# A change to a kernel

A Trainium2 kernel in raw Bass. Each change is traced through the code before it is run; then its result is given, and at the end why.

## The inputs

From the reference program:

~~~python
kernel_name = 'mk_seq_postln_d1_jaxref_r8_e687d2'
_drawn_inputs = setup_inputs
def setup_inputs(seed: int=0):
    np.random.seed(seed)
    _w = jnp.asarray
    def _L0_attn_setup():
        import jax, jax.numpy as jnp
        import numpy as np
        DIM = 128
        HEADS = 16
        HEAD_DIM = DIM // HEADS
        FEAT = 32
        B, N = (4, 512)
        def _elu1(x):
            return jnp.where(x > 0, x + 1.0, jnp.exp(x))
        key = jax.random.key(seed)
        k_x, k_qkv, k_proj, k_wo, k_bo = jax.random.split(key, 5)
        x = jax.random.normal(k_x, (B, N, DIM), dtype=jnp.float32)
        w_qkv = jax.random.normal(k_qkv, (DIM, 3 * DIM), dtype=jnp.float32) * (1.0 / np.sqrt(DIM))
        proj_matrix = jax.random.normal(k_proj, (HEADS, HEAD_DIM, FEAT), dtype=jnp.float32) * (1.0 / np.sqrt(HEAD_DIM))
        w_out = jax.random.normal(k_wo, (DIM, DIM), dtype=jnp.float32) * (1.0 / np.sqrt(DIM))
        b_out = jax.random.normal(k_bo, (DIM,), dtype=jnp.float32) * 0.01
        return {'x': x, 'w_qkv': w_qkv, 'proj_matrix': proj_matrix, 'w_out': w_out, 'b_out': b_out}
    _L0_attn_in = _L0_attn_setup()
    def _L0_ffn_setup():
        import jax, jax.numpy as jnp
        import numpy as np
        B, S, H, F, E = (4, 256, 128, 512, 8)
        key = jax.random.key(seed)
        ks = jax.random.split(key, 8)
        s = 1.0 / np.sqrt(H)
        sf = 1.0 / np.sqrt(F)
        return {'x': jax.random.normal(ks[0], (B, S, H), jnp.float32), 'wr': jax.random.uniform(ks[1], (H, E), jnp.float32, -s, s), 'br': jax.random.uniform(ks[2], (E,), jnp.float32, -s, s), 'w1': jax.random.uniform(ks[3], (E, H, F), jnp.float32, -s, s), 'b1': jax.random.uniform(ks[4], (E, F), jnp.float32, -s, s), 'w2': jax.random.uniform(ks[5], (E, F, H), jnp.float32, -sf, sf), 'b2': jax.random.uniform(ks[6], (E, H), jnp.float32, -sf, sf)}
    _L0_ffn_in = _L0_ffn_setup()
    _d = {'L0_attn_x': _L0_attn_in['x'], 'L0_attn_w_qkv': _L0_attn_in['w_qkv'], 'L0_attn_proj_matrix': _L0_attn_in['proj_matrix'], 'L0_attn_w_out': _L0_attn_in['w_out'], 'L0_attn_b_out': _L0_attn_in['b_out'], 'L0_ffn_wr': _L0_ffn_in['wr'], 'L0_ffn_br': _L0_ffn_in['br'], 'L0_ffn_w1': _L0_ffn_in['w1'], 'L0_ffn_b1': _L0_ffn_in['b1'], 'L0_ffn_w2': _L0_ffn_in['w2'], 'L0_ffn_b2': _L0_ffn_in['b2']}
    _x0 = _d['L0_attn_x']
    _d['L0_attn_x'] = jax.random.normal(jax.random.fold_in(jax.random.key(seed), 1), (4, 1024, 128), dtype=_x0.dtype)
    del _x0
    return _d
def setup_inputs(seed=0):
    import zlib
    import numpy as np
    out = dict(_drawn_inputs(seed))
    spreads = {}
    factors = {'L0_ffn_b1': 3.144}
    for name, (base, spread) in spreads.items():
        noise = np.random.default_rng([zlib.crc32(name.encode()), seed]).standard_normal(out[name].shape)
        drawn = base * np.exp(spread * noise) if base else spread * noise
        out[name] = jnp.asarray(drawn.astype(out[name].dtype))
    for name, factor in factors.items():
        out[name] = (out[name] * factor).astype(out[name].dtype)
    return out
~~~

## The kernel

This version passes the check below. Parts that the changes do not touch are left out, as marked.

~~~python
from contextlib import ExitStack
import concourse.bass as bass
from concourse import mybir
F32 = mybir.dt.float32
F32R = mybir.dt.float32r
BF16 = mybir.dt.bfloat16
I32 = mybir.dt.int32
ALU = mybir.AluOpType
ACT = mybir.ActivationFunctionType
AX = mybir.AxisListType
ENG = mybir.EngineType
P = 128
LN_EPS = 1e-5
DEN_EPS = 1e-8
def build(nc, x, w_qkv, proj, w_out, b_out, wr, br, w1, b1, w2, b2, out):
    B, N, D = x.shape
# ... lines 17 to 21 left out
    G = T // GT
# ... lines 23 to 37 left out
    with ctx:
        def sb(name, shape, dt=F32):
            return ctx.enter_context(nc.sbuf_tensor(name, shape, dt))
        def sem(name):
            return ctx.enter_context(nc.semaphore(name))
        pair = [ctx.enter_context(nc.psum_tensor(f"pair{i}", [P, 1024], F32)) for i in range(3)]
        bank = [pair[i // 2][:, (i % 2) * 512:(i % 2 + 1) * 512] for i in range(6)]
        bank += [ctx.enter_context(nc.psum_tensor(f"bank{i}", [P, 512], F32)) for i in range(6, 8)]
        ident = sb("ident", [P, P])
        before = sb("before", [P, P], BF16)
# ... lines 48 to 55 left out
        mean_of = sb("mean_of", [P, P])
        wr_mid = sb("wr_mid", [P, E])
        woutT = sb("woutT", [P, P])
        bout_col = sb("bout_col", [P, 1])
        bout_score = sb("bout_score", [P, E])
        block_mask = sb("block_mask", [P, 2 * D])
        ones_kv = sb("ones_kv", [P, CD])
        den_eps = sb("den_eps", [P, 1])
        zero = sb("zero", [P, 1])
        minus_one = sb("minus_one", [P, 1])
        share = sb("share", [P, 1], BF16)
        wout_sb = sb("wout_sb", [P, D + E])
        bout_sb = sb("bout_sb", [P, D])
        wr_sb = sb("wr_sb", [P, E])
        br_sb = sb("br_sb", [P, E])
        WB = 6
        w1_slot = sb("w1_slot", [P, WB, FF])
        WX = FF + D + FC
        w2_sb = sb("w2_sb", [P, E * WX])
# ... lines 75 to 80 stand in the diff
        x_all = sb("x_all", [P, T, D])
        xT_all = sb("xT_all", [P, 2, T * P], F32R)
        KB = 4
        kfeat = sb("kfeat", [P, KB, NF])
        VB = 2 * GT
        ksum = sb("ksum", [P, 2, NF])
        vals = sb("vals", [P, VB, D + E])
        x_score = sb("x_score", [P, T, E])
        kvT = sb("kvT", [P, 2 * D])
        kv_diag = sb("kv_diag", [P, B * 2 * D])
        QB = 4
        XR = 4
        qexp = sb("qexp", [P, QB, 512])
        qfeat = sb("qfeat", [P, 2, C, 512])
        den_inv = sb("den_inv", [P, 2, 512])
        newton = sb("newton", [P, 512])
        attnT = sb("attnT", [P, 2, GT * P])
        res = sb("res", [P, 2, GT, D])
        stats = sb("stats", [P, GT, 6])
# ... lines 100 to 170 left out
        zeroed = sem("zeroed")
# ... lines 172 to 195 left out
        kv_pre = sem("kv_pre")
        k_exp = sem("k_exp")
        k_min = sem("k_min")
        k_neg = sem("k_neg")
        k_done = sem("k_done")
        v_ready = sem("v_ready")
        kv_added = sem("kv_added")
        ksum_ready = sem("ksum_ready")
        ksum_added = sem("ksum_added")
        kvT_kept = sem("kvT_kept")
        kvT_turned = sem("kvT_turned")
        kv_kept = sem("kv_kept")
        xb_done = sem("xb_done")
        q_pre = sem("q_pre")
        q_exp = sem("q_exp")
        q_done = sem("q_done")
        den_pre = sem("den_pre")
        attn_pre = sem("attn_pre")
        log_ready = sem("log_ready")
        inv_ready = sem("inv_ready")
        newton_ready = sem("newton_ready")
        rden_ready = sem("rden_ready")
        attnT_ready = sem("attnT_ready")
        out_pre = sem("out_pre")
        res_ready = sem("res_ready")
        stats_ready = sem("stats_ready")
        mv_ready = sem("mv_ready")
        ve_ready = sem("ve_ready")
        rstd_ready = sem("rstd_ready")
        shift_ready = sem("shift_ready")
        number_ready = sem("number_ready")
        x1_ready = sem("x1_ready")
        mid_ready = sem("mid_ready")
        scaled_ready = sem("scaled_ready")
        score_ready = sem("score_ready")
        top_ready = sem("top_ready")
        is_top_ready = sem("is_top_ready")
        tops_counted = sem("tops_counted")
        onehot_ready = sem("onehot_ready")
        rank_pre = sem("rank_pre")
        row_ready = sem("row_ready")
        pick_ready = sem("pick_ready")
        next_ready = sem("next_ready")
        dest_ready = sem("dest_ready")
# ... lines 240 to 262 left out
        def reach(eng, s, count):
            if not isinstance(count, int) or count > 0:
                eng.wait_ge(s, count)
# ... lines 266 to 277 left out
                    last = nc.tensor.matmul(out[:, to], weights[:, w, :], moving[:, m, of], start=(start and w + m == 0), stop=(w == 1))
            return last
        HALF = NF // 2
        UT, UB = T // 2, TB // 2
        def pair_sums(u):
            return u - (u + 1) // UB if u > 0 else 0
        def summed(u):
            return u % UB < UB - 1
        kv_spans = [(slice(0, HALF), slice(0, HALF)), (slice(512, 512 + HALF + D + E), slice(HALF, NF + D + E))]
        keys = [pair[i][:, :].rearrange("p (a f) -> p a f", a=2)[:, :, 0:HALF] for i in range(3)]
        values = [pair[i][:, 512 + HALF:512 + HALF + D + E] for i in range(3)]
        kvT_part = [pair[i][:, HALF:512] for i in range(3)]
        kv_bank, xT_bank = bank[6], bank[7]
        def kvT_pair(b):
            return ((b + 1) * TB + 4) % 3 if b < B - 1 else 2
        kexp = qexp
        hT = qfeat[:, 0, 2:4, :]
        q_bank = [bank[7], bank[0], bank[1], bank[2]]
        num_bank, den_bank = bank[3], bank[6]
        o_tiles = pair[2][:, :].rearrange("p (a f) -> p a f", a=2)[:, :, 0:2 * (D + E)].rearrange("p a (i f) -> p a i f", i=2)
# ... lines 298 to 303 stand in the diff
        BATCHES = [range(0, 6), range(29, 32), range(32, 34), range(34, 37)]
        ROOTS = [range(t, t + 4) for t in range(6, 26, 4)] + [range(26, 29)]
        ROOT_OF = {t: n for n, tiles in enumerate(ROOTS) for t in tiles}
        ROOT_STEPS = 12
        ROOT_FROM = {tiles[-1] + 1 + i: (n, 4 * i) for n, tiles in enumerate(ROOTS) for i in range(ROOT_STEPS // 4)}
        ALONE = BATCHES[-1][-1] + 1
        assert ALONE == NT - 2
        LAST_OF = {tiles[-1]: j for j, tiles in enumerate(BATCHES)}
        BATCH_OF = {t: j for j, tiles in enumerate(BATCHES) for t in tiles}
        LAST_ROWS = len(BATCHES[-1])
        MOST_ROWS = max(len(tiles) for tiles in BATCHES)
        NORMALISED_IN = {s: (s - 6,) for s in range(6, 28)}
        NORMALISED_IN |= {28: (22, 23), 29: (24,), 30: (25,), 31: (26,), 32: (27, 28), 33: (29, 30), 34: (31,), 35: (32, 33)}
        POWER_BEFORE = {27: 1, 30: 2, 34: 3}
        assert MOST_ROWS <= 6
        assert sorted(t for tiles in NORMALISED_IN.values() for t in tiles) == list(range(ALONE - LAST_ROWS))
        assert all(BATCHES[BATCH_OF[t]][-1] <= s if t in BATCH_OF else ROOTS[ROOT_OF[t]][-1] + 3 <= s
                   for s, tiles in NORMALISED_IN.items() for t in tiles)
        def row_slot(t):
            return xs[:, t, :] if t < XS else xs_more[:, t - XS, :]
        block = ctx.enter_context(nc.Block(no_gpsimd_drain=True))
        @block.sync
        def _(sp):
# ... lines 327 to 352 left out
            def load_rows(t):
                reach(sp, xs_turned, t - XS + 1)
                at = offset(sp, ENG.SP, row_tab, t, E * CAP - P)
                sp.dma_start(row_slot(t), sorted_rows[bass.ds(at, P), :]).then_inc(xs_loaded[t % XS], 16)
            def load_weights(t):
                reach(sp, hid_pre, t - WB + 1)
# ... lines 359 to 385 left out
            for t in range(NB, NT):
                load_rows(t)
                if t + 2 < NT:
                    load_weights(t + 2)
            sp.wait_ge(stored, 16 * NT)
        @block.gpsimd
        def _(pool):
            g_ = nc.gpsimd
            g_.memset(ones_bf[:, :], 1.0)
            g_.memset(share[:, :], 1.0 / P).then_inc(ones_ready, 1)
            g_.memset(ident[:, :], 1.0).then_inc(zeroed, 1)
            g_.memset(head_mask[:, :], 1.0).then_inc(zeroed, 1)
            g_.memset(mean_of[:, :], 1.0 / D)
            g_.memset(zero[:, :], 0.0)
            g_.memset(minus_one[:, :], -1.0)
            g_.memset(den_eps[:, :], DEN_EPS)
            g_.memset(ln_eps[:, :], LN_EPS)
            pool.wait_ge(zeroed, 2)
            g_.affine_select(out=ident[:, :], in_=ident[:, :], compare_op=ALU.is_equal, fill=0.0, base=0,
# ... lines 405 to 411 stand in the diff
                             pattern=[[HD, H]], channel_multiplier=-1).then_inc(mask_ready, 1)
            g_.memset(ones_kv[:, :], 1.0)
            g_.memset(onehot[:, :, :], 0.0)
            g_.memset(minus_half[:, :], -0.5)
            g_.memset(same_tile[:, :, :], 1.0).then_inc(zeroed, 1)
            g_.memset(ones_e[:, :], 1.0)
            g_.memset(tiles_end[:, :], 0.0)
            g_.memset(second_end[:, :], float(NA))
            pool.wait_ge(zeroed, 6)
            g_.memset(same_tile[:, :, 0:1], 0.0)
            g_.affine_select(out=before[:, :], in_=before[:, :], compare_op=ALU.is_gt, fill=0.0, base=0,
                             pattern=[[1, P]], channel_multiplier=-1)
            g_.affine_select(out=block_mask[:, :], in_=block_mask[:, :], compare_op=ALU.is_ge, fill=0.0, base=0,
                             pattern=[[0, 2 * C], [-F, HC], [0, HD]], channel_multiplier=1).then_inc(zeroed, 1)
            pool.wait_ge(zeroed, 7)
            g_.affine_select(out=block_mask[:, :], in_=block_mask[:, :], compare_op=ALU.is_ge, fill=0.0, base=F - 1,
                             pattern=[[0, 2 * C], [F, HC], [0, HD]], channel_multiplier=-1)
            g_.iota(region[:, :], pattern=[[CAP, E]], base=0, channel_multiplier=0, allow_small_or_imprecise_dtypes=True)
            g_.iota(next_row[:, :], pattern=[[CAP, E]], base=0, channel_multiplier=0, allow_small_or_imprecise_dtypes=True)
            g_.iota(tile_no[:, :], pattern=[[1, NT]], base=0, channel_multiplier=0, allow_small_or_imprecise_dtypes=True)
            g_.iota(region_up[:, :], pattern=[[CAP, E]], base=1 - P, channel_multiplier=0,
                    allow_small_or_imprecise_dtypes=True).then_inc(pool_consts, 1)
            g_.memset(pad_rows[:, :, :], 0.0).then_inc(zeroed, 1)
            pool.wait_ge(zeroed, 8)
            g_.iota(pad_rows[:, :, D:D + 1].bitcast(I32), pattern=[[0, PR], [0, 1]], base=NO_TOKEN, channel_multiplier=0).then_inc(pads_ready, 1)
            g_.memset(x1[:, :, :, :], 0.0).then_inc(zeroed, 1)
            def residual_base(g):
                tiles = slice(g * GT, (g + 1) * GT)
                pool.wait_ge(x_turned, (g + 1) * GT)
                g_.tensor_tensor(x_all[:, tiles, :], x_all[:, tiles, :],
                                 bout_sb[:, :].unsqueeze(1).to_broadcast([P, GT, D]), ALU.add).then_inc(xb_done, 1)
            def score_base(g):
                tiles = slice(g * GT, (g + 1) * GT)
                at = g * GT % VB
                pool.wait_ge(v_ready, (g + 1) * GT)
                pool.wait_ge(wout_ready, 2)
                g_.tensor_tensor(x_score[:, tiles, :], vals[:, at:at + GT, D:D + E],
                                 bout_score[:, :].unsqueeze(1).to_broadcast([P, GT, E]), ALU.add).then_inc(xw_ready, 1)
            def inverse_deviation(g):
                par = g % 2
# ... lines 452 to 457 stand in the diff
                    pool.wait_ge(zeroed, 9)
                if g >= XR:
                    pool.wait_ge(scattered[ring], 16 * GT * (g // XR))
                g_.iota(x1[:, ring, :, D:D + 1].bitcast(I32), pattern=[[P, GT], [0, 1]], base=g * GT * P,
                        channel_multiplier=1).then_inc(number_ready, 1)
            def scatter(g, tiles):
                ring = g % XR
                pool.wait_ge(dest_ready, g + 1)
                pool.wait_ge(number_ready, g + 1)
                if g == 0:
                    pool.wait_ge(prefilled, 16 * NPF)
                for i in tiles:
                    pool.wait_ge(x1_ready, GT * g + i + 1)
                    g_.indirect_dma_start(out=sorted_rows, out_offset=bass.IndirectOffsetOnAxis(ap=dest[:, ring, i:i + 1], axis=0),
                                          in_=x1[:, ring, i, :], in_offset=None).then_inc(scattered[ring], 16)
# ... lines 473 to 478 stand in the diff
                    inverse_deviation(s - 2)
                    token_numbers(s - 2)
            last_token = pool.to_reg(B * N - 1)
            def inverse_deviations(j):
                at = slice(BATCHES[j][0], BATCHES[j][-1] + 1)
                pool.wait_ge(ve3_ready, j + 1)
                g_.tensor_tensor(rstd3[:, at], ve3[:, at], minus_half[:, 0:len(BATCHES[j])], ALU.pow).then_inc(rstd3_ready, 1)
            kept = [0]
            def keep_apart():
                reach(pool, apart_set, kept[0])
                g_.memset(apart[:, :], 0.0).then_inc(apart_set, 1)
                kept[0] += 1
            def store(t):
                pool.wait_ge(y_ready, t + 1)
                g_.indirect_dma_start(out=out_rows, out_offset=bass.IndirectOffsetOnAxis(ap=row_slot(t)[:, D:D + 1].bitcast(I32), axis=0),
                                      in_=row_slot(t)[:, 0:D], in_offset=None, bounds_check=last_token,
                                      oob_is_err=False).then_inc(stored, 16)
                if t < 10:
                    keep_apart()
            def pair_sum(u):
                n = pair_sums(u)
                pool.wait_ge(k_done, 2 * u + 2)
                reach(pool, ksum_added, n - 1)
# ... lines 502 to 531 left out
        def _(pe):
# ... lines 533 to 550 left out
            def turn_group(g):
                pe.wait_ge(x_loaded[g], 16)
                reach(pe, xT_low, g)
                for i in range(GT):
                    nc.tensor.transpose(xT_bank[:, i * P:(i + 1) * P], x_all[:, g * GT + i, :], ident[:, :]).then_inc(x_turned, 1)
            def keys_values(t):
# ... lines 557 to 563 left out
                reach(pe, k_done, t - 2)
                reach(pe, v_ready, t - 2)
# ... lines 566 to 575 left out
            def add_kv(t):
# ... lines 577 to 579 left out
                if t % TB == 0:
                    reach(pe, kvT_kept, b)
# ... lines 582 to 605 left out
            def q_chunk(g, k):
                n = g * C + k
                reach(pe, q_done, n - QB + 1)
                if n in (1, 2):
                    pe.wait_ge(k_done, T - 1)
                    pe.wait_ge(v_ready, T - 1)
                mm(q_bank[n % QB][:, :], ones_bf[:, :], share[:, :].to_broadcast([P, 512]), start=True, stop=False)
                product(q_bank[n % QB], wq_part[:, :, k * P:(k + 1) * P], xT_all[:, :, g * 512:(g + 1) * 512],
                        [(slice(0, 512), slice(0, 512))], start=False).then_inc(q_pre, 1)
# ... lines 615 to 617 left out
            for u in range(UT + 3):
                if u == UT + 2:
                    q_chunk(0, 2)
# ... lines 621 to 629 left out
                if 0 <= u - 1 < UT:
                    if u == UT:
                        q_chunk(0, 0)
                    add_kv(2 * u - 2)
                    if (u - 1) % UB:
                        add_pair_sum(u - 2)
                    if u == UT:
                        q_chunk(0, 1)
                    add_kv(2 * u - 1)
            def attend_half(g, a, out, done):
                b = g * GT // TB
                for k in range(C):
                    heads = slice(k * CD, (k + 1) * CD)
                    at = (b * 2 + a) * D + k * CD
                    last = mm(out[heads, :], kv_diag[:, at:at + CD], qfeat[:, g % 2, k, :], start=True, stop=True, skip_group_check=True)
                last.then_inc(done, 1)
            def denominators(g):
                pe.wait_ge(q_done, C * (g + 1))
                pe.wait_ge(kv_kept, B)
                reach(pe, newton_ready, g)
                attend_half(g, 1, den_bank, den_pre)
            def numerators(g):
                reach(pe, attnT_ready, g)
                attend_half(g, 0, num_bank, attn_pre)
            def stay_awake(n, out):
                for _ in range(n):
                    mm(out, ones_bf[:, :], share[:, :].to_broadcast([P, 512]), start=True, stop=True)
            def project(g):
                pe.wait_ge(attnT_ready, g + 1)
                reach(pe, res_ready, g)
                reach(pe, mid_ready, g)
                for i in range(GT):
                    last = mm(o_tiles[:, i // 2, i % 2, :], attnT[:, g % 2, i * P:(i + 1) * P], wout_sb[:, :],
                              start=True, stop=True)
                last.then_inc(out_pre, 1)
            def ranks(g):
                pe.wait_ge(onehot_ready, g + 1)
                reach(pe, next_ready, g)
                reach(pe, row_ready, g)
                if g < G - 3:
                    pe.wait_ge(mid_ready, g + 2)
                mm(rank_slots(g), before[:, :], onehot[:, :, :].rearrange("p i e -> p (i e)"), start=True, stop=False)
                for i in range(GT):
                    last = mm(rank_slots(g)[:, (i + 1) * E:(GT + 1) * E], ones_bf[:, :],
                              onehot[:, i:i + 1, :].to_broadcast([P, GT - i, E]), start=False, stop=(i == GT - 1))
                last.then_inc(rank_pre, 1)
            def group_step(s):
                if 0 < s < G:
# ... lines 678 to 689 stand in the diff
            w_at = {}
            def weights_of(t):
                w_at[t] = offset(pe, ENG.PE, w_tab, t, (E - 1) * WX)
                if t == 0:
                    pe.wait_ge(ffn_in, 16 * (FC + 1))
            def turn(t):
                pe.wait_ge(xs_loaded[t % XS], 16 * (t // XS + 1))
                reach(pe, xsT_ready, t)
                nc.tensor.transpose(xs_bank[:, 0:P], row_slot(t)[:, 0:D], ident[:, :]).then_inc(xs_turned, 1)
            def up(t):
                pe.wait_ge(xsT_ready, t + 1)
                pe.wait_ge(w1_loaded[t % WB], 16 * (t // WB + 1))
                reach(pe, hT_ready, FC * (t - 1))
                for k in range(FC):
                    last = mm(h_bank[t % 2][:, k * P:(k + 1) * P], w1_slot[:, t % WB, k * P:(k + 1) * P], xsT[:, t % 2, :],
                              start=True, stop=True)
                last.then_inc(hid_pre, 1)
            def down(t):
                if t == 0:
                    pe.wait_ge(attnT_ready, G)
# ... lines 710 to 712 left out
                reach(pe, yx_ready, t - 3)
# ... lines 714 to 763 left out
        def _(act):
            a_ = nc.scalar
            a_.preload_act_table_set("natural_log_exp_and_others")
            act.wait_ge(w_turned, 2)
            a_.copy(wT[:, :, :].rearrange("p a b -> p (a b)"), bank[0][:, 0:2 * P]).then_inc(w_turn_kept, 1)
            act.wait_ge(ident_ready, 1)
            a_.copy(wkv_part[:, 0, NF:NF + D], wqkv_sb[:, 2 * D:3 * D]).then_inc(w_high, 1)
            def high_weights(part, of):
                a_.copy(part[:, 0, 0:NF], of).then_inc(w_high, 1)
            act.wait_ge(w_feat_pre, 1)
            high_weights(wkv_part, bank[2][:, :])
            def keep_xT(g):
                act.wait_ge(x_turned, (g + 1) * GT)
                a_.copy(xT_all[:, 0, g * 512:(g + 1) * 512], xT_bank[:, :]).then_inc(xT_high, 1)
            def exp_keys(t):
                act.wait_ge(kv_pre, t + 1)
                reach(act, k_done, t - 2)
                e = kexp[:, t % 3, :].rearrange("p (a f) -> p a f", a=2)
                if t % 2:
                    a_.activation(e, keys[t % 3], ACT.Relu, bias=zero[:, :], scale=-1.0).then_inc(k_neg, 1)
                    act.wait_ge(k_neg, t // 2 + 1)
                    a_.activation(kexp[:, t % 3, :], kexp[:, t % 3, :], ACT.Exp, bias=zero[:, :], scale=-1.0).then_inc(k_exp, 1)
                else:
                    a_.activation(e, keys[t % 3], ACT.Exp).then_inc(k_exp, 1)
            def keep_values(t):
# ... lines 789 to 791 left out
                a_.copy(vals[:, t % VB, :], values[t % 3]).then_inc(v_ready, 1)
            def keep_kvT(b):
                act.wait_ge(kv_added, (b + 1) * TB)
                reach(act, kvT_turned, b)
                a_.copy(kvT[:, :], kv_bank[:, 0:2 * P]).then_inc(kvT_kept, 1)
            def exp_q(g, k):
                n = g * C + k
                act.wait_ge(q_pre, n + 1)
                reach(act, q_done, n - QB + 1)
                if n in (0, 2, 3):
                    act.wait_ge(k_done, (T - 2, 0, T - 1, T)[n])
                a_.activation(qexp[:, (n + 2) % QB, :], q_bank[n % QB][:, :], ACT.Exp, bias=minus_one[:, :]).then_inc(q_exp, 1)
            keep_xT(0)
            act.wait_ge(w_feat_pre, 2)
            high_weights(wq_part, bank[5][:, :])
            act.wait_ge(wout_turned, 1)
            a_.copy(woutT[:, :], bank[4][:, 0:P]).then_inc(woutT_ready, 1)
            for u in range(UT + 2):
                if u == UT + 1:
                    exp_q(0, 0)
                    exp_q(0, 1)
                if u > UB and u % UB == 1:
                    keep_kvT(u // UB - 1)
                if 0 <= u < UT:
                    for t in (2 * u, 2 * u + 1):
                        exp_keys(t)
                        keep_values(t)
                if u % 2 == 0 and u // 2 + 1 < G:
                    keep_xT(u // 2 + 1)
# ... lines 821 to 826 stand in the diff
            def layer_norm(g, tiles=range(GT)):
                par = g % 2
                act.wait_ge(shift_ready, g + 1)
                act.wait_ge(number_ready, g + 1)
                for i in tiles:
                    a_.activation(x1[:, g % XR, i, 0:D], res[:, par, i, :], ACT.Identity,
                                  bias=shift[:, par, i:i + 1], scale=rstd[:, par, i:i + 1]).then_inc(x1_ready, 1)
            def group_step(s):
                if 0 < s < G:
                    exp_q(s, 0)
                    exp_q(s, 1)
                if s < G:
                    exp_q(s, 2)
                if 0 <= s - 3 < G:
                    layer_norm(s - 3)
                if 0 <= s - 1 < G:
                    inverse(s - 1)
                if s < G:
                    exp_q(s, 3)
            w_at = {}
            def keep_rows(t):
                act.wait_ge(xs_turned, t + 1)
                reach(act, hid_pre, t - 1)
                a_.copy(xsT[:, t % 2, :], xs_bank[:, 0:P]).then_inc(xsT_ready, 1)
                w_at[t] = offset(act, ENG.Activation, w_tab, t, (E - 1) * WX)
            def gelu(t):
                if t == 0:
                    act.wait_ge(b1_ready, 1)
                    act.wait_ge(attn_pre, G)
                reach(act, y_pre, t - 1)
                act.wait_ge(hid_pre, t + 1)
                for k in range(FC):
                    a_.activation(hT[:, t % 2, k * P:(k + 1) * P], h_bank[t % 2][:, k * P:(k + 1) * P], ACT.Gelu,
                                  bias=w2_sb[:, bass.ds(w_at[t] + (FF + D + k), 1)]).then_inc(hT_ready, 1)
            def tile_step(s):
                if s + 2 < NT:
                    keep_rows(s + 2)
                if s + 1 < NT:
                    gelu(s + 1)
# ... lines 866 to 868 left out
            a_.preload_act_table_set("gelu_and_others")
# ... lines 870 to 886 left out
            a_.preload_act_table_set("natural_log_exp_and_others")
            def inverse_deviation(n, tiles):
                at = slice(tiles[0] - ALONE, tiles[-1] + 1 - ALONE)
                act.wait_ge(mv3_ready, tiles[-1] + 1)
                a_.activation(log3[:, at], mv3[:, tiles[0]:tiles[-1] + 1, 1], ACT.Ln, bias=ln_eps[:, :]).then_inc(log3_ready, 1)
                act.wait_ge(log3_ready, n + 1)
                a_.activation(inv3[:, at], log3[:, at], ACT.Exp, bias=zero[:, :], scale=-0.5).then_inc(inv3_ready, 1)
# ... lines 894 to 896 left out
        def _(dve):
# ... lines 898 to 900 left out
            v.tensor_tensor(proj_diag[:, :, :], proj_sb[:, :].unsqueeze(1).to_broadcast([P, H, F]),
                            head_mask[:, :].unsqueeze(2).to_broadcast([P, H, F]), ALU.mult).then_inc(proj_ready, 1)
            dve.wait_ge(w_high, 1)
            v.tensor_tensor(wkv_part[:, 1, NF:NF + D], wqkv_sb[:, 2 * D:3 * D], wkv_part[:, 0, NF:NF + D].bitcast(F32),
                            ALU.subtract).then_inc(w_low, 1)
            def low_weights(part, of):
                v.tensor_tensor(part[:, 1, 0:NF], of, part[:, 0, 0:NF].bitcast(F32), ALU.subtract).then_inc(w_low, 1)
# ... lines 908 to 910 left out
            v.tensor_tensor(wr_mid[:, :], wr_sb[:, :], bank[3][:, 0:E], ALU.subtract).then_inc(wr_mid_ready, 1)
# ... lines 912 to 914 left out
            v.tensor_tensor(wkv_part[:, 1, NF + D:NF + D + E], wr_mid[:, :], wkv_part[:, 0, NF + D:NF + D + E].bitcast(F32),
                            ALU.subtract).then_inc(wr_low, 1)
            def low_part(g):
                cols = slice(g * 512, (g + 1) * 512)
                dve.wait_ge(xT_high, g + 1)
                v.tensor_tensor(xT_all[:, 1, cols], xT_bank[:, :], xT_all[:, 0, cols].bitcast(F32),
                                ALU.subtract).then_inc(xT_low, 1)
            def features(t):
# ... lines 923 to 930 left out
                reach(dve, kv_added, t - KB + 1)
# ... lines 932 to 938 left out
            def keep_kv(b):
                dve.wait_ge(kvT_turned, b + 1)
                v.tensor_tensor(kv_diag[:, b * 2 * D:(b + 1) * 2 * D], kvT_part[kvT_pair(b)], block_mask[:, :],
                                ALU.mult).then_inc(kv_kept, 1)
# ... lines 943 to 957 left out
                    low_part(u // 2 + 1)
            def q_features(g, k):
                n = g * C + k
                dve.wait_ge(q_exp, n + 1)
                reach(dve, attn_pre, g - 1)
                v.scalar_tensor_tensor(qfeat[:, g % 2, k, :], q_bank[n % QB][:, :], 1.0, qexp[:, (n + 2) % QB, :],
                                       ALU.max, ALU.min).then_inc(q_done, 1)
            q_features(0, 0)
            q_features(0, 1)
            keep_kv(B - 1)
            def newton_first(g):
                dve.wait_ge(inv_ready, g + 1)
                v.scalar_tensor_tensor(newton[:, :], den_bank[:, :], DEN_EPS, den_inv[:, g % 2, :],
                                       ALU.add, ALU.mult).then_inc(newton_ready, 1)
            def newton_second(g):
                dve.wait_ge(newton_ready, g + 1)
                v.scalar_tensor_tensor(newton[:, :], newton[:, :], 2.0, den_inv[:, g % 2, :],
                                       ALU.subtract, ALU.mult).then_inc(rden_ready, 1)
            def normalise(g):
# ... lines 977 to 984 stand in the diff
                reach(dve, x1_ready, GT * (g - 1))
                v.tensor_tensor(res[:, g % 2, :, :].rearrange("p (a i) d -> p a i d", a=2), o_tiles[:, :, :, 0:D],
                                x_all[:, g * GT:(g + 1) * GT, :].rearrange("p (a i) d -> p a i d", a=2), ALU.add).then_inc(res_ready, 1)
            def add_x_score(g):
                dve.wait_ge(xw_ready, g + 1)
                v.tensor_tensor(mid_score[:, g % 2, :, :].rearrange("p (a i) d -> p a i d", a=2), o_tiles[:, :, :, D:D + E],
                                x_score[:, g * GT:(g + 1) * GT, :].rearrange("p (a i) d -> p a i d", a=2),
                                ALU.add).then_inc(mid_ready, 1)
            def statistics(g, i):
                dve.wait_ge(res_ready, g + 1)
                v.bn_stats(stats[:, i, :], res[:, g % 2, i, :]).then_inc(stats_ready, 1)
            def moments(g, i):
                dve.wait_ge(stats_ready, GT * g + i + 1)
                v.bn_aggr(mean_var[:, g % 2, i, :], stats[:, i, :]).then_inc(mv_ready, 1)
            def add_epsilon(g):
                dve.wait_ge(mv_ready, GT * (g + 1))
                v.tensor_scalar(var_eps[:, g % 2, :], mean_var[:, g % 2, :, 1], LN_EPS, None, ALU.add).then_inc(ve_ready, 1)
            def shift_of(g):
                par = g % 2
                dve.wait_ge(rstd_ready, g + 1)
                reach(dve, x1_ready, GT * (g - 1))
                v.scalar_tensor_tensor(shift[:, par, :], mean_var[:, par, :, 0], -1.0, rstd[:, par, :],
                                       ALU.mult, ALU.mult).then_inc(shift_ready, 1)
            def scale_scores(g):
# ... lines 1009 to 1011 left out
                v.tensor_tensor(scaled[:, :, :], mid_score[:, par, :, :], rstd[:, par, :].unsqueeze(2).to_broadcast([P, GT, E]),
                                ALU.mult).then_inc(scaled_ready, 1)
# ... lines 1014 to 1024 left out
            def count_best(g):
                dve.wait_ge(is_top_ready, g + 1)
                v.tensor_tensor_scan(tops_so_far[:, :, :].rearrange("p i e -> p (i e)"),
                                     same_tile[:, :, :].rearrange("p i e -> p (i e)"),
                                     is_top[:, :, :].rearrange("p i e -> p (i e)"), 0.0, ALU.mult, ALU.add).then_inc(tops_counted, 1)
            def choose(g):
                dve.wait_ge(tops_counted, g + 1)
                reach(dve, rank_pre, g)
                v.scalar_tensor_tensor(onehot[:, 0:GT, :], tops_so_far[:, :, :], 1.0, is_top[:, :, :],
                                       ALU.is_equal, ALU.mult).then_inc(onehot_ready, 1)
            def counts(g):
                return rank_slots(g).rearrange("p (i e) -> p i e", e=E)
            def row_numbers(g):
                dve.wait_ge(rank_pre, g + 1)
                reach(dve, next_ready, g)
                v.tensor_tensor(row_of[:, :, :], counts(g)[:, 0:GT, :], next_row[:, :].unsqueeze(1).to_broadcast([P, GT, E]),
                                ALU.add).then_inc(row_ready, 1)
            def next_rows(g):
                dve.wait_ge(row_ready, g + 1)
                v.tensor_tensor(next_row[:, :], counts(g)[:, GT, :], next_row[:, :], ALU.add).then_inc(next_ready, 1)
            def pick_rows(g):
                v.tensor_tensor(row_pick[:, :, :], row_of[:, :, :], onehot[:, 0:GT, :], ALU.mult).then_inc(pick_ready, 1)
            def rows(g):
                ring = g % XR
                dve.wait_ge(pick_ready, g + 1)
                if g >= XR:
                    dve.wait_ge(scattered[ring], 16 * GT * (g // XR))
                with nc.allow_low_precision(reason="row numbers are exact integers"):
                    v.tensor_reduce(dest[:, ring, :], row_pick[:, :, :], AX.X, ALU.add).then_inc(dest_ready, 1)
            def group_step(s):
                attn, route = 0 <= s - 2 < G, 0 <= s - 3 < G
                if attn:
# ... lines 1057 to 1069 stand in the diff
                if route:
# ... lines 1071 to 1076 stand in the diff
                    q_features(s, 1)
                if route:
                    is_best(s - 3)
                q_features(s, 2)
                if route:
                    count_best(s - 3)
                if attn:
                    add_x(s - 2)
                if route:
                    choose(s - 3)
                if attn:
                    add_x_score(s - 2)
                    for i in range(GT):
                        statistics(s - 2, i)
                    for i in range(GT):
                        moments(s - 2, i)
                if route:
                    row_numbers(s - 3)
                if attn:
                    add_epsilon(s - 2)
                if route:
# ... lines 1098 to 1105 left out
            def used_rows(start):
                tab().tensor_tensor(used_i[:, :], next_row[0:1, :], start[0:1, :], ALU.subtract).then_inc(tab_step, 1)
# ... lines 1108 to 1116 left out
            def jumps_of(tiles, n):
                tab().tensor_tensor(past_jump[:, tiles, :], past[:, tiles, :],
                                    jump[:, :].unsqueeze(1).to_broadcast([1, n, E - 1]), ALU.mult).then_inc(tab_step, 1)
            def sum_jumps(tiles):
                tab().tensor_reduce(t_jump[:, tiles], past_jump[:, tiles, :], AX.X, ALU.add).then_inc(tab_step, 1)
            def first_weights_of(tiles):
                tab().tensor_scalar(e_tab[:, tiles], t_expert[:, tiles], float(FF), None, ALU.mult).then_inc(tab_step, 1)
            def offsets_of(tiles):
                tab().tensor_scalar(w_tab[:, tiles], t_expert[:, tiles], float(WX), None, ALU.mult).then_inc(tab_step, 1)
# ... lines 1126 to 1146 left out
            def root(n, i):
# ... lines 1148 to 1153 left out
                reach(dve, guess_step, ROOT_STEPS * n + i)
# ... lines 1155 to 1159 left out
                elif i == 2:
                    op = v.tensor_scalar(first.bitcast(I32), halved, -1.0, float(0x5F3759DF), ALU.mult, ALU.add)
                elif i % 3 == 0:
                    op = v.tensor_tensor(scaled_guess, ve3[:, at], now, ALU.mult)
                elif i % 3 == 1:
                    op = v.scalar_tensor_tensor(less, scaled_guess, -0.5, now, ALU.mult, ALU.mult)
                else:
                    op = v.scalar_tensor_tensor(better, less, 1.5, now, ALU.add, ALU.mult)
                op.then_inc(guess_step, 1)
            def normalise_tile(t):
# ... lines 1170 to 1174 left out
                v.tensor_scalar(row, row, mv3[:, t, 0:1], rstd3[:, t:t + 1], ALU.subtract, ALU.mult).then_inc(y_ready, 1)
# ... lines 1176 to 1206 left out
            newton_second(5)
            scale_scores(4)
            used_tiles()
            normalise(5)
# ... lines 1211 to 1213 left out
            tab().tensor_tensor_scan(tiles_end[:, 1:E + 1], ones_e[:, :], tiles_f[:, :], 0.0, ALU.mult, ALU.add).then_inc(tab_step, 1)
# ... lines 1215 to 1227 left out
            tab().tensor_tensor(first_tiles[:, :], tiles_end[:, 1:E + 1], tiles_end[:, 0:E], ALU.subtract).then_inc(tab_step, 1)
            choose(4)
            add_x_score(5)
            tab().tensor_scalar(jump[:, :], first_tiles[:, 0:E - 1], -float(P), float(CAP), ALU.mult, ALU.add).then_inc(tab_step, 1)
# ... lines 1232 to 1236 left out
            newton_second(6)
            tab().scalar_tensor_tensor(row_tab[:, first], tile_no[:, first], float(P), t_jump[:, first], ALU.mult, ALU.add
# ... lines 1239 to 1242 left out
            normalise(6)
# ... lines 1244 to 1254 left out
            newton_second(7)
            add_x_score(6)
            normalise(7)
# ... lines 1258 to 1286 left out
            tab().tensor_tensor(left[:, :], tiles_f[:, :], first_tiles[:, :], ALU.subtract).then_inc(tab_step, 1)
# ... lines 1288 to 1290 left out
            tab().tensor_tensor_scan(second_end[:, 1:E + 1], ones_e[:, :], left[:, :], float(NA), ALU.mult, ALU.add).then_inc(tab_step, 1)
# ... lines 1292 to 1298 left out
            tab().tensor_tensor(second_tiles[:, :], second_end[:, 1:E + 1], second_end[:, 0:E], ALU.subtract).then_inc(tab_step, 1)
# ... lines 1300 to 1304 left out
            tab().tensor_tensor(kept[:, :], both_tiles[:, 0:E - 1], first_tiles[:, 1:E], ALU.subtract).then_inc(tab_step, 1)
            moments(7, 2)
            moments(7, 3)
            tab().tensor_scalar(jump[:, :], kept[:, :], -float(P), float(CAP), ALU.mult, ALU.add).then_inc(tab_step, 1)
# ... lines 1309 to 1313 left out
            tab().tensor_scalar(base[:, :], first_tiles[:, 0:1], -float(NA), float(P), ALU.add, ALU.mult).then_inc(tab_step, 1)
            row_moments(0)
            tab().scalar_tensor_tensor(t_row[:, second], tile_no[:, second], float(P), t_jump[:, second], ALU.mult, ALU.add
# ... lines 1317 to 1372 left out
            tab().tensor_tensor(left[:, :], tiles_f[:, :], both_tiles[:, :], ALU.subtract).then_inc(tab_step, 1)
            weights_of(8)
            add_row(7)
            tab().tensor_tensor_scan(tiles_end[:, 1:E + 1], ones_e[:, :], left[:, :], float(NB), ALU.mult, ALU.add).then_inc(tab_step, 1)
            add_bias(8)
            tab().tensor_tensor(kept[:, :], tiles_f[:, 0:E - 1], both_tiles[:, 1:E], ALU.subtract).then_inc(tab_step, 1)
            row_statistics(7)
            tab().tensor_scalar(jump[:, :], kept[:, :], -float(P), float(CAP), ALU.mult, ALU.add).then_inc(tab_step, 1)
# ... lines 1381 to 1388 left out
            tab().tensor_scalar(base[:, :], both_tiles[:, 0:1], -float(NB), float(P), ALU.add, ALU.mult).then_inc(tab_step, 1)
            row_statistics(8)
            tab().scalar_tensor_tensor(t_row[:, rest], tile_no[:, rest], float(P), t_jump[:, rest], ALU.mult, ALU.add
# ... lines 1392 to 1403 left out
            def root_first(n, tiles):
                dve.wait_ge(inv3_ready, n + 1)
                at = slice(tiles[0] - ALONE, tiles[-1] + 1 - ALONE)
                v.scalar_tensor_tensor(var_inv[:, at], mv3[:, tiles[0]:tiles[-1] + 1, 1], LN_EPS, inv3[:, at],
                                       ALU.add, ALU.mult).then_inc(root_step, 1)
            def root_second(n, tiles):
                dve.wait_ge(root_step, 3 * n + 1)
                at = slice(tiles[0] - ALONE, tiles[-1] + 1 - ALONE)
                v.scalar_tensor_tensor(half_less[:, at], var_inv[:, at], -0.5, inv3[:, at], ALU.mult, ALU.mult).then_inc(root_step, 1)
            def root_third(n, tiles):
                dve.wait_ge(root_step, 3 * n + 2)
                at = slice(tiles[0] - ALONE, tiles[-1] + 1 - ALONE)
                v.scalar_tensor_tensor(rstd3[:, tiles[0]:tiles[-1] + 1], half_less[:, at], 1.5, inv3[:, at],
                                       ALU.add, ALU.mult).then_inc(root_step, 1)
            def normalise_alone(t, n):
                row = row_slot(t)[:, 0:D]
                dve.wait_ge(root_step, 3 * n + 3)
                v.tensor_scalar(row, row, mv3[:, t, 0:1], rstd3[:, t:t + 1], ALU.subtract, ALU.mult).then_inc(y_ready, 1)
# ... lines 1422 to 1462 left out
~~~

## The check

Each version is built for the chip and then run in the instruction-level simulator with its race detector on. The run must end, and the outputs must be finite and agree with the reference within bounds. A version can fail by a data race, a semaphore race, a deadlock, NaN or inf, wrong values, a read of memory that it has not written, or a refusal by the build. The simulator fills memory that was never written with NaN and refuses most reads of bytes that still belong to an earlier tile.

## Change 1, to the kernel above

~~~diff
--- before.py
+++ after.py
@@ -75,6 +75,7 @@
         w2_parts = w2_sb[:, :].rearrange("p (e x) -> p e x", e=E)
         b1_rows = sb("b1_rows", [E * FC, P])
         minus_half = sb("minus_half", [P, 6])
+        num_inv = sb("num_inv", [P, 512])
         apart = sb("apart", [P, 408])
         region = sb("region", [P, E])
         region_up = sb("region_up", [P, E])
@@ -298,6 +299,7 @@
         def rank_slots(g):
             return bank[5 if g < G - 3 else 7][:, 384:384 + (GT + 1) * E]
         xs_bank, h_bank, y_bank = bank[0], [bank[1], bank[2]], [bank[3], bank[6], bank[4], bank[5]]
+        POOL_GROUPS = G - 3
         GA, GB = 4, 6
         NA, NB = [-((E * (P - 1) - g * GT * P) // P) for g in (GA, GB)]
         assert NA < XS < NB < NT and (NT - XS) * RW <= T * D and (NB - XS) * RW <= 2 * GT * D
@@ -405,7 +407,8 @@
                              pattern=[[-1, P]], channel_multiplier=1).then_inc(ident_ready, 1)
             g_.affine_select(out=head_mask[:, :], in_=head_mask[:, :], compare_op=ALU.is_ge, fill=0.0, base=0,
                              pattern=[[-HD, H]], channel_multiplier=1).then_inc(zeroed, 1)
-            g_.memset(block_mask[:, :], 1.0).then_inc(zeroed, 1)
+            g_.memset(block_mask[:, 0:D], -1.0)
+            g_.memset(block_mask[:, D:2 * D], 1.0).then_inc(zeroed, 1)
             g_.memset(before[:, :], 1.0).then_inc(zeroed, 1)
             pool.wait_ge(zeroed, 3)
             g_.affine_select(out=head_mask[:, :], in_=head_mask[:, :], compare_op=ALU.is_ge, fill=0.0, base=HD - 1,
@@ -452,6 +455,11 @@
                 pool.wait_ge(ve_ready, g + 1)
                 reach(pool, x1_ready, GT * (g - 1))
                 g_.tensor_tensor(rstd[:, par, :], var_eps[:, par, :], minus_half[:, 0:GT], ALU.pow).then_inc(rstd_ready, 1)
+            def numerators_times_inverse(g):
+                pool.wait_ge(inv_ready, g + 1)
+                pool.wait_ge(attn_pre, g + 1)
+                reach(pool, attnT_ready, g)
+                g_.tensor_tensor(num_inv[:, :], num_bank[:, :], den_inv[:, g % 2, :], ALU.mult).then_inc(rden_ready, 1)
             def token_numbers(g):
                 ring = g % XR
                 if g == 0:
@@ -473,6 +481,8 @@
                     if g >= G - 3 and (i < GT - 1 or g == G - 1):
                         keep_apart()
             def group_step(s):
+                if 0 <= s - 2 < POOL_GROUPS:
+                    numerators_times_inverse(s - 2)
                 if 0 <= s - 4 < G:
                     scatter(s - 4, range(GT))
                 if 0 <= s - 2 < G:
@@ -678,12 +688,14 @@
                     q_chunk(s, 0)
                     q_chunk(s, 1)
                     q_chunk(s, 2)
+                if 0 <= s - 2 < POOL_GROUPS:
+                    q_chunk(s, 3)
                 if 0 <= s - 2 < G:
                     project(s - 2)
                 if 0 <= s - 1 < G:
                     denominators(s - 1)
                     numerators(s - 1)
-                if s < G:
+                if s < G and not 0 <= s - 2 < POOL_GROUPS:
                     q_chunk(s, 3)
                 if 0 <= s - 3 < G:
                     ranks(s - 3)
@@ -821,6 +833,7 @@
             def inverse(g):
                 act.wait_ge(den_pre, g + 1)
                 reach(act, rden_ready, g - 1)
+                reach(act, newton_ready, g - 1)
                 a_.activation(den_inv[:, g % 2, :], den_bank[:, :], ACT.Ln, bias=den_eps[:, :]).then_inc(log_ready, 1)
                 act.wait_ge(log_ready, g + 1)
                 a_.activation(den_inv[:, g % 2, :], den_inv[:, g % 2, :], ACT.Exp, bias=zero[:, :], scale=-1.0).then_inc(inv_ready, 1)
@@ -977,8 +990,12 @@
                 dve.wait_ge(rden_ready, g + 1)
                 dve.wait_ge(attn_pre, g + 1)
                 reach(dve, out_pre, g - 1)
-                v.scalar_tensor_tensor(attnT[:, g % 2, :], num_bank[:, :], -1.0, newton[:, :],
-                                       ALU.mult, ALU.mult).then_inc(attnT_ready, 1)
+                if g < POOL_GROUPS:
+                    v.scalar_tensor_tensor(attnT[:, g % 2, :], newton[:, :], 2.0, num_inv[:, :],
+                                           ALU.subtract, ALU.mult).then_inc(attnT_ready, 1)
+                else:
+                    v.scalar_tensor_tensor(attnT[:, g % 2, :], num_bank[:, :], 1.0, newton[:, :],
+                                           ALU.mult, ALU.mult).then_inc(attnT_ready, 1)
             def add_x(g):
                 dve.wait_ge(out_pre, g + 1)
                 dve.wait_ge(xb_done, g + 1)
@@ -1057,13 +1074,8 @@
                     newton_first(s - 2)
                 if s > 3:
                     rows(s - 4)
-                if attn:
-                    newton_second(s - 2)
                 if route:
                     scale_scores(s - 3)
-                if attn:
-                    normalise(s - 2)
-                if route:
                     shift_of(s - 3)
                 if s:
                     q_features(s - 1, 3)
@@ -1071,6 +1083,8 @@
                     bias_scores(s - 3)
                 if s:
                     q_features(s, 0)
+                if attn:
+                    normalise(s - 2)
                 if route:
                     best_score(s - 3)
                 if s:
~~~

### Trace

1. The hunks in order.
 - `num_inv`, [P, 512] F32, is a new SBUF tensor, 2 KiB per partition.
 - `POOL_GROUPS = G - 3`.
 - `block_mask` is filled -1.0 in columns 0:D and 1.0 in D:2D. One `zeroed` increment remains.
 - The new Pool function `numerators_times_inverse(g)` reads `num_bank` and `den_inv`, writes `num_inv` and increments `rden_ready`.
 - Pool `group_step` calls it for `s - 2` in 0..POOL_GROUPS-1, ahead of the scatter.
 - PE moves `q_chunk(s, 3)` ahead of `project(s - 2)` for those steps.
 - ACT `inverse` gains `reach(act, newton_ready, g - 1)`.
 - DVE `normalise` splits into two forms.
 - DVE `group_step` loses `newton_second(s - 2)`, and `normalise(s - 2)` moves after `q_features(s, 0)`.

2. Sizes. `q_features` is called with `C` equal to 4 chunks per group, and `x` is (4, 1024, 128), so there are 4096 tokens. With P = 128, T = 32, GT = 4 and G = 8, so `POOL_GROUPS` is 5. The tail still calls `newton_second(5)`, `(6)` and `(7)`. Groups 0..4 take the Pool path and 5..7 the DVE path, which covers all 8. The SBUF total cannot be formed because declarations are left out, and growth is 2 KiB.

3. Does the sign survive? `kv_diag` is `kvT_part * block_mask`. `attend_half(g, 0, num_bank, ...)` uses columns `(b * 2 + 0) * D`, the negated half. `attend_half(g, 1, den_bank, ...)` uses the +1 half. So num_bank = -N and den_bank = Dn.
 - Group 0: `newton` = (Dn + eps)*inv = r, num_inv = -N*inv, and attnT = (r - 2)*(-N*inv) = N*inv*(2 - r). That is the Newton result.
 - Group 5: `newton_second` gives (r - 2)*inv, and times 1.0 * (-N) it gives the same.
 - Both `affine_select` calls fill 0.0 and pass the kept values through, so -1 stays. The algebra holds.

4. Does the first `block_mask` memset have an order before its reader? It has no increment of its own. The second memset follows on Pool, and the readers come after `pool.wait_ge(zeroed, 6)`. Each Q7 core serves its own 16 partitions of every instruction and starts the next instruction after finishing its share, and both memsets and the select keep the same partitions. The count of `zeroed` increments is unchanged, so the constants 2, 3, 6, 7, 8 and 9 keep their meaning.

5. Operands of the new Pool instruction: `g_.tensor_tensor(num_inv[:, :], num_bank[:, :], den_inv[:, g % 2, :], ALU.mult)`, where `g_ = nc.gpsimd`.
 - `num_inv` and `den_inv` come from `sb(...)`, hence `nc.sbuf_tensor`.
 - `num_bank, den_bank = bank[3], bank[6]`. `bank[3]` is `pair[1][:, 512:1024]`, and `pair` is built with `ctx.enter_context(nc.psum_tensor(f"pair{i}", [P, 1024], F32))`. No later printed line rebinds `num_bank`, and PE writes it as a matmul output in `attend_half(g, 0, num_bank, attn_pre)`. So input 0 is PSUM.
 - The Trainium skill's PSUM page states that GpSimd can neither read nor write PSUM, and that an operation on it with a PSUM operand fails the back end's verifier ("GPSIMD Instructions cannot access PSUM").
 - Is the call reachable? Pool `group_step(s)` with `0 <= s - 2 < 5` calls it for s = 2..6. Whatever the timing, the instruction is emitted when the program is built.
 - The other printed Pool compute instructions use only SBUF operands, among them `x_all`/`bout_sb`, `vals`/`bout_score`, `var_eps`/`minus_half`. The PSUM read on this engine is new, and this is a build-time refusal.

6. Would the waits have been sound otherwise? `normalise(g)` for g < 5 waits on `rden_ready`, `attn_pre` and `out_pre`, then reads `newton[:, :]`. Before the change `newton_second` carried `dve.wait_ge(newton_ready, g + 1)`, and `rden_ready` came from it. Now `rden_ready` comes from Pool, whose waits are `inv_ready`, `attn_pre` and `attnT_ready` at count g. None implies `newton_ready` at g + 1.
 - At s = 2, DVE issues `newton_first(0)`, then `q_features(1, 3)`, `q_features(2, 0)` and `normalise(0)`.
 - `q_features(2, 0)` waits for `q_exp` 9, fed by PE's `q_chunk(2, 0)`. That chunk precedes `q_chunk(2, 3)`, whose wait for `q_done` 8 is the first PE wait covering `newton_first(0)`, and `denominators(1)` with its `reach(pe, newton_ready, 1)`.
 - So no printed semaphore edge covers the read of `newton`. Intervening DVE instructions reduce the stale-read exposure on silicon, since the Vector page measures one intervening operation as enough, yet a detector that demands semaphore edges could report it. It is a possible second fault, met only after a successful build.

7. Mixed incrementers of `rden_ready`: Pool supplies counts 1..5 and DVE 6..8. `newton_second(5)` is issued after `normalise(4)`, which waits for count 5, so DVE cannot increment ahead of Pool. No semaphore ambiguity there.

8. `num_inv` reuse: `numerators_times_inverse(g)` has `reach(pool, attnT_ready, g)`, so group g - 1's reader is done. `den_inv` reuse: at group 2 ACT rewrites slot 0 after `rden_ready` 1 and `newton_ready` 1, covering the Pool and DVE readers of group 0. `num_bank` reuse: PE waits for `attnT_ready` at g, after Pool's read for g - 1.

9. Deadlock at s = 2: Pool waits for `inv_ready` 1 and `attn_pre` 1, supplied in step 1 by ACT and PE. PE's early `q_chunk(2, 3)` has n = 11 and needs `q_done` 8, that is `q_features(1, 3)`, which DVE issues before `normalise(0)`. `project(0)` then waits for `attnT_ready` 1, which needs only Pool and earlier PE work. At s = 6 the same holds with n = 27, `q_done` 24, and `normalise(4)` after it. At s = 7 `q_chunk(7, 3)` returns to its old place. No cycle appears in the printed lines.

10. Weighing. The sign change, the ring reuse and the moved chunk close. The missing `newton_ready` wait is a possible race at run time. The Pool read of `bank[3]` is illegal independently of any schedule and is met while building, so it comes first. The forecast is that the build refuses the kernel because a GpSimd instruction names a PSUM operand.

Verdict before the run: the build refuses it (chance of passing: 2 in 100).

### Result

The version was refused by the build.

~~~text
ValueError: I-908 (InstTensorTensor): ins[0], tensor 'pair1', is in PSUM, which the Pool engine (nc.gpsimd) cannot read or write, and the compiler refuses it. Issue this instruction on nc.vector or nc.scalar, or give it a tensor in SBUF
  line 393, in build: @block.gpsimd
  line 523, in _: group_step(s)
  line 485, in group_step: numerators_times_inverse(s - 2)
  line 462, in numerators_times_inverse: g_.tensor_tensor(num_inv[:, :], num_bank[:, :], den_inv[:, g % 2, :], ALU.mult).then_inc(rden_ready, 1)
~~~

## Trying a fix

Step 5 found it: I-908's ins[0], 'pair1', is num_bank, refused on Pool at line 462. ScalarE must first copy it into num_inv, with a completion count, so Pool still multiplies. Step 6's missing newton_ready wait in normalise needs mending too.

~~~diff
--- before.py
+++ after.py
@@ -215,4 +215,5 @@
         log_ready = sem("log_ready")
         inv_ready = sem("inv_ready")
+        num_kept = sem("num_kept")
         newton_ready = sem("newton_ready")
         rden_ready = sem("rden_ready")
@@ -458,7 +459,6 @@
             def numerators_times_inverse(g):
                 pool.wait_ge(inv_ready, g + 1)
-                pool.wait_ge(attn_pre, g + 1)
-                reach(pool, attnT_ready, g)
-                g_.tensor_tensor(num_inv[:, :], num_bank[:, :], den_inv[:, g % 2, :], ALU.mult).then_inc(rden_ready, 1)
+                pool.wait_ge(num_kept, g + 1)
+                g_.tensor_tensor(num_inv[:, :], num_inv[:, :], den_inv[:, g % 2, :], ALU.mult).then_inc(rden_ready, 1)
             def token_numbers(g):
                 ring = g % XR
@@ -838,4 +838,8 @@
                 act.wait_ge(log_ready, g + 1)
                 a_.activation(den_inv[:, g % 2, :], den_inv[:, g % 2, :], ACT.Exp, bias=zero[:, :], scale=-1.0).then_inc(inv_ready, 1)
+                if g < POOL_GROUPS:
+                    act.wait_ge(attn_pre, g + 1)
+                    reach(act, attnT_ready, g)
+                    a_.copy(num_inv[:, :], num_bank[:, :]).then_inc(num_kept, 1)
             def layer_norm(g, tiles=range(GT)):
                 par = g % 2
@@ -992,4 +996,5 @@
                 reach(dve, out_pre, g - 1)
                 if g < POOL_GROUPS:
+                    dve.wait_ge(newton_ready, g + 1)
                     v.scalar_tensor_tensor(attnT[:, g % 2, :], newton[:, :], 2.0, num_inv[:, :],
                                            ALU.subtract, ALU.mult).then_inc(attnT_ready, 1)
~~~

Pool now reads only SBUF. The copy waits for attn_pre g + 1 and attnT_ready g, so the matmul is complete and num_inv's previous reader is done; num_kept orders Pool behind it. PE reaches numerators(g) without needing the copy, so no cycle appears. The newton wait closes step 6's race. One more semaphore and left-out lines remain risks, as does the SBUF growth of 2 KiB; a pass is likely. Chance of passing: 83 in 100.

The patched version passed the check.

The pass confirms that Pool may multiply once the numerators lie in SBUF; the patched version was not run on a chip. The patch cures the fault. The forecast's "PE reaches numerators(g) without needing the copy" holds only for group g's own copy: `reach(pe, attnT_ready, g)` needs group g - 1's. ScalarE now waits for `attn_pre` before `exp_q(s, 3)`. Moving that PE wait to `num_kept` would not free PE from group g - 1's copy, because `project(g - 1)`, which PE issues before `numerators(g)`, waits for the same count of `attnT_ready`. The try's "ScalarE must first copy it" is too strict: VectorE can read PSUM as well. No run tested the `newton_ready` wait alone.

## Why change 1 failed

The deciding rule stands in the message and in the Trainium skill's PSUM page: GpSimd can neither read nor write PSUM. Before the change, in the printed lines, only DVE reads `num_bank` under that name, in `normalise`, and DVE may read PSUM. `newton` was protected as well: `newton_second` waited for `newton_ready` and itself raised the `rden_ready` that `normalise` awaited.

On a chip. The build refuses this version, so no program exists and nothing reaches a chip.

The trace in hindsight. Step 5 decided it, by following `num_bank` through its alias to the allocation. One phrase of step 9 is too narrow: `attnT_ready` 1 does not need only Pool and earlier PE work. `normalise(0)` stands behind `q_features(2, 0)` on DVE, which waits for ACT's `exp_q(2, 0)`; that in turn needs `q_chunk(2, 0)`, which PE issues before `project(0)`, so no cycle follows from it.

Recounted: G = 8, POOL_GROUPS = 5, n = 11 and 27 for the early `q_chunk`, with `q_done` 8 and 24. Step 6's second fault, `normalise` reading `newton` with no wait for `newton_ready`, is absent from the patched version; whether the detector would have reported it was not run.

The refusal itself settles nothing in steps 7 to 9 on semaphore counts, buffer reuse and deadlock, since nothing was simulated then. The patched version's pass bears on them, but with the ScalarE copy and the waits it adds.

The definitions of C and GT in step 2 are left out, but printed lines agree with 4 for both: each group has the chunks 0 to 3 with `n = g * C + k`, and a slot of `attnT`, GT * P columns wide, is written from the 512 columns of `num_bank`.

To carry over. When work moves to the Pool engine, resolve every operand through its aliases to the call that allocates it, and confirm that it is not `nc.psum_tensor`; also list the waits that went with the instruction removed from the old engine.
